# A change to a kernel

A Trainium2 kernel in raw Bass for eight cores. Each change is traced through the code before it is run; then its result is given, and at the end why.

## The inputs

From the reference program:

~~~python
kernel_name = 'mk_seq_postln_d1_jaxref_2048_d365c6'
~~~

The reference program's inputs, by name, type and shape, before any split over the cores:

~~~text
L0_attn_u: float32 [4, 4096, 2048]
L0_attn_A_factors: float32 [8, 2, 2]
L0_attn_W_b_rank: float32 [2048, 64]
L0_attn_W_b_state: float32 [64, 256]
L0_attn_W_c_rank: float32 [256, 64]
L0_attn_W_c_model: float32 [64, 2048]
L0_attn_D_vec: float32 [2048]
L0_ffn_gate_w: float32 [8192, 2048]
L0_ffn_gate_b: float32 [8192]
L0_ffn_val_w: float32 [8192, 2048]
L0_ffn_val_b: float32 [8192]
L0_ffn_out_w: float32 [2048, 8192]
L0_ffn_out_b: float32 [2048]
~~~

## The kernel

This version passes the check below. Parts that the changes do not touch are left out, as marked.

~~~python
import contextlib
import numpy as np
import ml_dtypes
import concourse.bass as bass
import concourse.mybir as mybir
from concourse.bass_utils import run_bass_kernel_spmd
F32 = mybir.dt.float32
BF16 = mybir.dt.bfloat16
FP8 = mybir.dt.float8e4
I32 = mybir.dt.int32
BF = ml_dtypes.bfloat16
AF = mybir.ActivationFunctionType
ALU = mybir.AluOpType
AX = mybir.AxisListType
NCORE = 8
TOK = 2048
DM = 2048
HID = 8192
NT = 16
NK = 16
NH = 64
NJ = 2 * NH
NA = 28
NVA = 25
NG = 4
UT = 256
NU = TOK // UT
NAB = 4
INV_D = 1.0 / DM
INV_W = 1.0 / (DM * HID)
EPS = 1e-5
MAGIC = 12582912.0
NWS = 4
NWQ = 4
NOW = 4
NHS = 3
NHQ = 20
NZ = 6
(C_EPS, C_TG, C_TGI, C_TV, C_TVI, C_TO, C_TOI, C_ISV, C_TOTG, C_TOTV,
 C_TOTO, C_ISO) = range(12)
G_, V_ = 0, 1
JOBS = [(G_, i) for i in range(NA)]
# ... lines 43 to 46 left out
VORDER = [i for m, i in JOBS if m == V_]
VAL_AT = [[] for _ in range(NJ)]
for _q in range(NH):
    VAL_AT[_q * NVA // NH].append(_q)
OWS = NA
OWQ = OWS + 50
OW_AT = [[] for _ in range(NJ + 1)]
for _q in range(NH):
    OW_AT[OWS + _q * 50 // NH].append(_q)
    OW_AT[OWQ + _q * (NJ - 1 - OWQ) // NH].append(NH + _q)
C_GXI = 16
C_MH = 32
C_S2 = 48
C_SH = 64
C_T = 80
NCOL = 112
def build_program(debug=False):
    nc = bass.Bass("TRN2", target_bir_lowering=False,
                   dynamic_dma_scratch_size=4096)
    def dram_in(name, shape, dt=F32):
        return nc.dram_tensor(name, shape, dt, kind="ExternalInput").ap()
# ... lines 68 to 70 left out
    ow_h = dram_in("ow", [NH, 128, DM])
# ... lines 72 to 82 left out
    out_h = nc.dram_tensor("out", [TOK, DM], F32, kind="ExternalOutput").ap()
    scr_kind = "ExternalOutput" if debug else "Internal"
    x1_scr = nc.dram_tensor("x1_scr", [NT, 128, DM], F32, kind=scr_kind).ap()
    sg_scr = nc.dram_tensor("sg_scr", [NA, 128, TOK], F32, kind=scr_kind).ap()
    h_scr = nc.dram_tensor("h_scr", [NH, 128, TOK], F32, kind=scr_kind).ap()
    oq_scr = nc.dram_tensor("oq_scr", [4, 4, 128, 16, 512], FP8,
                            kind=scr_kind).ap()
    ctx = contextlib.ExitStack()
    def keep(name, shape, dt=F32):
        return ctx.enter_context(nc.sbuf_tensor(name, shape, dt))
    cols = keep("cols", [128, NCOL])
    idf = keep("idf_s", [128, 128])
    idb = keep("idb_s", [128, 128], BF16)
    ones = keep("ones", [128, 128])
    acc_w = [keep("acc_g", [128, NH]), keep("acc_v", [128, NH])]
    acc_o = keep("acc_o", [128, NH])
    gbc = keep("gbc", [128, NH])
    vbc = keep("vbc", [128, NH])
    a_bc = keep("a_bc", [64, 32])
    rs = keep("rs", [128, 2])
    zs = keep("zs", [128, 16])
    junk = [keep("junk%d" % i, [128, 2048], BF16) for i in range(2)]
    p12 = contextlib.ExitStack()
    def shared(name, shape, dt=F32):
        return p12.enter_context(nc.sbuf_tensor(name, shape, dt))
    X = shared("X", [128, NK, TOK], BF16)
    srow = shared("srow", [128, TOK])
    wst = [shared("wst%d" % i, [128, DM]) for i in range(NWS)]
    ph1 = contextlib.ExitStack()
    def first(name, shape, dt=F32):
        return ph1.enter_context(nc.sbuf_tensor(name, shape, dt))
    utb = [first("utb%d" % i, [128, 8, UT]) for i in range(4)]
# ... lines 115 to 127 left out
    def second(name, shape, dt=F32):
        return ph2.enter_context(nc.sbuf_tensor(name, shape, dt))
    wq = [second("wq%d" % i, [128, NK, 128], BF16) for i in range(NWQ)]
    oqb = [second("oqb%d" % i, [128, 4, 2, 512], FP8) for i in range(2)]
    sg = [second("sg%d" % i, [128, TOK]) for i in range(2)]
    hb = [second("hb%d" % i, [128, TOK]) for i in range(2)]
    hmax = second("hmax", [128, TOK])
    habs = second("habs", [128, TOK])
    os_ = [second("os%d" % i, [128, DM]) for i in range(2)]
    ph2.close()
    p12.close()
    def third(name, shape, dt=F32):
        return ctx.enter_context(nc.sbuf_tensor(name, shape, dt))
    hq = [third("hq%d" % i, [128, 4, 512], BF16) for i in range(NHQ)]
    owb = [third("owb%d" % i, [128, 16, 512], FP8) for i in range(NOW)]
    hs = [third("hs%d" % i, [128, 4, 512]) for i in range(NHS)]
    zb = [third("zb%d" % i, [128, DM]) for i in range(NZ)]
    shrow = third("shrow", [128, TOK])
    obb = third("obb", [128, DM])
    vst = [os_[0], os_[1], hb[0], hb[1]]
    wbs = x1b[0][0:64, 0:256]
    bf0 = x1b[0][0:64, 256:512]
# ... lines 150 to 153 left out
    pA = ctx.enter_context(nc.psum_tensor("pA", [128, 2048], F32))
    pB = ctx.enter_context(nc.psum_tensor("pB", [128, 2048], F32))
    pset = [pA, pB]
# ... lines 157 to 161 left out
    def sem(name):
        return ctx.enter_context(nc.semaphore(name))
    def sems(name, n):
        return [sem("%s%d" % (name, i)) for i in range(n)]
# ... lines 166 to 173 left out
    d_ow = sems("d_ow", NOW)
    d_hs = sems("d_hs", NHS)
    d_x1 = sems("d_x1", NZ)
# ... lines 177 to 179 left out
    st_oq = sems("st_oq", 2)
    st_out = sems("st_out", NZ)
# ... lines 182 to 201 left out
    v_toto = sem("v_toto")
    v_tho = sem("v_tho")
    v_oq = sem("v_oq")
    v_mh = sem("v_mh")
    v_bch = sem("v_bch")
    v_shrow = sem("v_shrow")
    v_hs = sem("v_hs")
    v_hq = sem("v_hq")
    v_z = sem("v_z")
    v_mean = sem("v_mean")
    v_out = sem("v_out")
    a_z = sem("a_z")
    a_rs = sem("a_rs")
# ... lines 215 to 221 left out
    a_zs = sem("a_zs")
# ... lines 223 to 234 left out
    p_shrow = sem("p_shrow")
    p_ch = sem("p_ch")
    def col(i, n=1):
        return cols[:, i:i + n]
    def w_src(j):
        return (gw_h if JOBS[j][0] == G_ else vw_h)[JOBS[j][1], :, :]
    def slot_count(i, n):
        return 16 * (i // n + 1)
    NPA = NH
    def sp(e):
# ... lines 245 to 254 left out
        def load_ut(b):
            if b >= 2:
                e.wait_ge(p_y, 2 * (b - 2) + 2)
            for q in range(2):
                i = b % 2 * 2 + q
                e.dma_start(utb[i][:, :, :].rearrange("p k t -> p (k t)"),
                            ut_h[b, q, :, :]).then_inc(d_ut[i], 16)
        def store_x1(s):
            e.wait_ge(v_x1, s + 1)
            e.dma_start(x1_scr[s, :, :], x1b[s % 2][:, :]
                        ).then_inc(st_x1[s % 2], 16)
        def load_pa(j):
            if j >= NWS:
                e.wait_ge(a_abs, j - NWS + 1)
            e.dma_start(wst[j % NWS][:, :], gw_h[(j + NWS) % NH, :, :]
                        ).then_inc(d_w[j % NWS], 16)
# ... lines 271 to 280 left out
        def load_w(j):
            e.wait_ge(v_wq, j - NWS + 1)
            e.dma_start(wst[j % NWS][:, :], w_src(j)
                        ).then_inc(d_w[j % NWS], 16)
        def load_os(n):
            if n >= 2:
                if n - 2 < NH:
                    e.wait_ge(a_oa, n - 1)
                else:
                    e.wait_ge(v_oq, n - 2 - NH + 1)
            e.dma_start(os_[n % 2][:, :], ow_h[n % NH, :, :]
                        ).then_inc(d_os[n % 2], 16)
        def store_oq(b):
            e.wait_ge(v_oq, 2 * b + 2)
            r = (b % 8) * 2
            e.dma_start(
                oq_scr[:, b // 8, :, r:r + 2, :].rearrange("n p k d -> p n (k d)"),
                oqb[b % 2][:, :, :, :].rearrange("p n k d -> p n (k d)")
            ).then_inc(st_oq[b % 2], 16)
        def store_h(v):
            e.wait_ge(v_h, v + 1)
            e.dma_start(h_scr[VORDER[v], :, :], hb[v % 2][:, :]
                        ).then_inc(st_h[v % 2], 16)
        def load_vs(q):
            if q >= 4:
                e.wait_ge(a_vabs, q - 3)
            e.dma_start(vst[q % 4][:, :], vw_h[q, :, :]
                        ).then_inc(d_vs[q % 4], 16)
        def store_sg(i):
            e.wait_ge(a_silu, i + 1)
            e.dma_start(sg_scr[i, :, :], sg[i % 2][:, :]
                        ).then_inc(st_sg[i % 2], 16)
        def load_sg(k):
            if k == 0:
                e.wait_ge(st_sg[0], 16 * (NA // 2))
                e.wait_ge(st_sg[1], 16 * (NA // 2))
            else:
                e.wait_ge(v_h, VORDER.index(k - 1) + 1)
            e.dma_start(sg[1][:, :], sg_scr[k, :, :]).then_inc(d_sg, 16)
        e.wait_ge(p_y, NT)
        e.wait_ge(v_xq, NT)
        e.wait_ge(p_xt, NT)
        for i in range(2):
            e.wait_ge(st_x1[i], 16 * (NT // 2))
        for q in VAL_AT[0]:
            load_vs(q)
# ... lines 327 to 329 left out
        for j in range(NJ):
# ... lines 331 to 343 left out
            if j >= NA and JOBS[j][0] == G_ and JOBS[j][1] < 2 * NA:
                load_sg(JOBS[j][1] - NA)
            for n in OW_AT[j - 1] if j else ():
                if n > NH and n % 2 == 1:
                    store_oq(oq_due)
                    oq_due += 1
        while oq_due < NH // 2:
            store_oq(oq_due)
            oq_due += 1
        store_h(NH - 1)
        def load_x1(g, t):
            n = 4 * g + t
            if n >= NZ:
                e.wait_ge(st_out[n % NZ], 16 * (n // NZ))
            e.dma_start(zb[n % NZ][:, :], x1_scr[n, :, :]
                        ).then_inc(d_x1[n % NZ], 16)
        def load_hs(q):
            if q >= NHS:
                e.wait_ge(v_hq, q - NHS + 1)
            g, c = q // 16, q % 16
            e.dma_start(hs[q % NHS][:, :, :],
                        h_scr[4 * c:4 * c + 4, :, g * 512:(g + 1) * 512]
                        .rearrange("k p t -> p k t")
                        ).then_inc(d_hs[q % NHS], 16)
        def load_ow(w):
            if w >= NOW:
                e.wait_ge(p_ch, 4 * (w - NOW) + 4)
            e.dma_start(owb[w % NOW][:, :, :], oq_scr[(w // 4) % 4, w % 4]
                        ).then_inc(d_ow[w % NOW], 16)
        def store_out(n):
            e.wait_ge(v_out, n + 1)
            e.dma_start(out_h[n * 128:(n + 1) * 128, :], zb[n % NZ][:, :]
                        ).then_inc(st_out[n % NZ], 16)
        e.wait_ge(p_job, NJ)
        for i in range(2):
            e.wait_ge(st_h[i], 16 * (NH // 2))
            e.wait_ge(st_oq[i], 16 * (NH // 4))
        for q in range(NHS):
            load_hs(q)
        for w in range(NOW):
            load_ow(w)
        e.wait_ge(p_shrow, 1)
        e.dma_start(obb[:, :], ob_h[:, :]).then_inc(d_ob, 16)
        for t in range(4):
            load_x1(0, t)
        for q in range(NHS, 16):
            load_hs(q)
        for g in range(NG):
            for n in range(4):
                if n == 0 and g >= 1:
                    for t in range(4):
                        store_out(4 * (g - 1) + t)
                if n == 1 and g >= 1:
                    for t in range(2, 4):
                        load_x1(g, t)
                if n == 2 and g + 1 < NG:
                    for t in range(2):
                        load_x1(g + 1, t)
                for e8 in range(8):
                    w = (g * 4 + n) * 4 + e8 // 2 + NOW
                    if e8 % 2 == 0 and w < NG * 4 * 4:
                        load_ow(w)
                    if g + 1 < NG:
                        if n == 2 and e8 >= 4:
                            load_hs((g + 1) * 16 + e8 - 4)
                        if n == 3:
                            for c in range(4 + e8 * 2, min(6 + e8 * 2, 16)):
                                load_hs((g + 1) * 16 + c)
        for t in range(4):
            store_out(4 * (NG - 1) + t)
        for i in range(NZ):
            e.wait_ge(st_out[i], 16 * len(range(i, NT, NZ)))
    def pe(e):
        def turn(s):
            e.wait_ge(v_xq, s + 1)
            if s >= 1:
                e.wait_ge(v_srow, s)
            if s % 2 == 1:
                e.wait_ge(v_t2, min((s + 1) // 2 + 2, NU))
            for k in range(NK):
                e.transpose(p_tr[:, k * 128:(k + 1) * 128],
                                 xq[s % 2][:, k * 128:(k + 1) * 128],
                                 idb[:, :])
            e.transpose(p_sr, gbx[s % 2][:, :], idf[:, :]
                        ).then_inc(p_xt, 1)
        def rank(b):
            if b >= 1:
                e.wait_ge(v_t2, b)
            for kt in range(NK):
                i = b % 2 * 2 + kt // 8
                if kt % 8 == 0:
                    e.wait_ge(d_ut[i], 16 * (b // 2 + 1))
                mm = e.matmul(p_t1[0:64, 0:UT],
                              wbr[:, kt * 64:(kt + 1) * 64],
                              utb[i][:, kt % 8, :],
                              start=(kt == 0), stop=(kt == NK - 1))
            mm.then_inc(p_t1s, 1)
        def state(b):
            e.wait_ge(v_t1, b + 1)
            if b >= 2:
                e.wait_ge(v_srow, 2 * b - 3)
            e.matmul(p_t2[0:64, 0:UT], gmat[:, :], t1b[b % 2][:, :],
                     start=True, stop=True).then_inc(p_t2s, 1)
        def model(s):
# ... lines 448 to 455 left out
            for c in range(4):
# ... lines 457 to 459 left out
                for k in range(4 * c, 4 * c + 4):
                    mm = e.matmul(p_y_[:, k * 128:(k + 1) * 128],
                                  utb[b % 2 * 2 + k // 8][:, k % 8, tok],
                                  dgm[:, k, :], start=False,
                                  stop=(k == 4 * c + 3))
            mm.then_inc(p_y, 1)
        e.wait_ge(d_wbr, 16)
        rank(0)
# ... lines 468 to 475 left out
        e.matmul(p_t2[0:64, 0:64], btT[:, 64:128], wcr[:, 64:128],
                 start=False, stop=True).then_inc(p_g, 1)
        e.wait_ge(v_g, 1)
        state(0)
# ... lines 480 to 495 left out
        for j in range(NJ):
# ... lines 497 to 512 left out
            elif j == 0:
                e.wait_ge(a_z, NT)
            else:
                e.wait_ge(v_srow, NT)
            for n in range(4):
                if j == 0:
                    e.wait_ge(v_xt, 4 * n + 4)
                for k in range(NK):
                    mm = e.matmul(ps[:, n * 512:(n + 1) * 512],
                                  wq[j % NWQ][:, k, :],
                                  X[:, k, n * 512:(n + 1) * 512],
                                  start=(k == 0), stop=(k == NK - 1))
            mm.then_inc(p_job, 1)
        e.wait_ge(v_max, NH)
        for s in range(NT):
            mm = e.transpose(pA[:, s * 128:(s + 1) * 128],
                             hmax[:, s * 128:(s + 1) * 128], idf[:, :])
        mm.then_inc(p_mt, 1)
        e.wait_ge(v_bch, 1)
        for s in range(NT):
            mm = e.transpose(pB[:, s * 128:(s + 1) * 128],
                             obb[:, s * 128:(s + 1) * 128], idf[:, :])
        mm.then_inc(p_shrow, 1)
        e.wait_ge(v_shrow, 1)
        for g in range(NG):
            for n in range(4):
                d = g * 4 + n
                ps = pset[d % 2]
                if d >= 2:
                    e.wait_ge(v_z, 4 * (d - 1))
                for c in range(16):
                    q = g * 16 + c
                    w = d * 4 + c // 4
                    if c % 4 == 0:
                        e.wait_ge(d_ow[w % NOW], slot_count(w, NOW))
                    if n == 0:
                        e.wait_ge(v_hq, q + 1)
                    for k in range(4):
                        kt = c * 4 + k
                        for t in range(4):
                            mm = e.matmul(
                                ps[:, t * 512:(t + 1) * 512],
                                hq[q % NHQ][:, k, t * 128:(t + 1) * 128],
                                owb[w % NOW][:, kt % 16, :],
                                start=(kt == 0), stop=(kt == NH - 1))
                    mm.then_inc(p_ch, 1)
    def dve(e):
        e.memset(col(C_EPS), float(EPS))
        e.memset(ones[:, :], 1.0)
        e.drain()
        e.engine_nop().then_inc(v_const, 1)
        e.wait_ge(d_setup, 9 * 16)
# ... lines 565 to 590 left out
        def take_t1(b):
            e.wait_ge(p_t1s, b + 1)
            e.tensor_copy(t1b[b % 2][:, :], p_t1[0:64, 0:UT]
                          ).then_inc(v_t1, 1)
        def take_t2(b):
            e.wait_ge(p_t2s, b + 1)
            e.tensor_copy(t2b[b % 2][:, :], p_t2[0:64, 0:UT]
                          ).then_inc(v_t2, 1)
        def mean_x(s):
            e.wait_ge(a_z, s + 1)
            e.tensor_single_scalar(col(C_T + s % 2), rs[:, s % 2:s % 2 + 1],
                                   -INV_D, ALU.mult).then_inc(v_sum, 1)
        def finish_x(s):
            nm, rc = col(C_T + s % 2), col(C_T + 6 + s % 2)
# ... lines 605 to 626 left out
            e.tensor_copy(gbx[s % 2][:, :], col(C_GXI + s)
                          .to_broadcast([128, 128])).then_inc(v_xq, 1)
        def put_xt(s):
            e.wait_ge(p_xt, s + 1)
            e.tensor_copy(X[:, :, s * 128:(s + 1) * 128],
                          p_tr.rearrange("p (k t) -> p k t", t=128)
                          ).then_inc(v_xt, 1)
            e.tensor_copy(srow[:, s * 128:(s + 1) * 128], p_sr
                          ).then_inc(v_srow, 1)
# ... lines 636 to 653 left out
        def threshold(base, total):
            e.tensor_scalar(col(base), total, INV_W, 1e-5, ALU.mult, ALU.max)
            e.drain()
            e.reciprocal(col(base + 1), col(base))
            e.drain()
# ... lines 659 to 664 left out
        def value_sums():
            e.wait_ge(a_vabs, NH)
            e.tensor_reduce(col(C_TOTV), acc_w[1][:, :], AX.X, ALU.add
                            ).then_inc(v_totv, 1)
            e.wait_ge(p_totv, 1)
            threshold(C_TV, pset[NVA % 2][:, 0:1])
            e.engine_nop().then_inc(v_thv, 1)
            e.tensor_single_scalar(vbc[:, :], vbc[:, :], col(C_TVI), ALU.mult)
        e.wait_ge(st_x1[1], 16 * (NT // 2))
        e.wait_ge(st_x1[0], 16 * (NT // 2))
        e.memset(hmax[:, :], 0.0)
        def clip_w(j):
            e.wait_ge(a_wq, j + 1)
            if j >= NWQ:
                e.wait_ge(p_job, j - NWQ + 1)
            e.tensor_scalar(wq[j % NWQ][:, :, :].rearrange("p k h -> p (k h)"),
                            wst[j % NWS][:, :].bitcast(I32), 1.0, -1.0,
                            ALU.min, ALU.max).then_inc(v_wq, 1)
        def clip_ow(c):
            n, b = NH + c, c // 2
            e.wait_ge(a_oq, c + 1)
            if c % 2 == 0 and b >= 2:
                e.wait_ge(st_oq[b % 2], 16 * (b // 2))
            e.tensor_scalar(oqb[b % 2][:, :, c % 2, :],
                            os_[n % 2][:, :].bitcast(I32)
                            .rearrange("p (n d) -> p n d", d=512), 1.0, -1.0,
                            ALU.min, ALU.max, saturate=False
                            ).then_inc(v_oq, 1)
        def out_w_sums():
            e.wait_ge(a_oa, NH)
            e.tensor_reduce(col(C_TOTO), acc_o[:, :], AX.X, ALU.add
                            ).then_inc(v_toto, 1)
            e.wait_ge(p_toto, 1)
            threshold(C_TO, pset[OWQ % 2][:, 0:1])
            e.engine_nop().then_inc(v_tho, 1)
        def take_max(v):
            e.wait_ge(a_habs, v + 1)
            e.tensor_tensor(hmax[:, :], hmax[:, :], habs[:, :], ALU.max
                            ).then_inc(v_max, 1)
# ... lines 704 to 706 left out
        for j in range(NJ):
# ... lines 708 to 717 left out
                for n in OW_AT[j - 1]:
                    if n >= NH:
                        clip_ow(n - NH)
            e.wait_ge(p_job, j + 1)
            ps = pset[j % 2]
            if mat == G_:
                b = i % 2 if i < NA else 0
                if 2 <= i < NA + 2:
                    e.wait_ge(st_sg[i % 2], 16 * (i // 2))
                e.tensor_tensor(sg[b][:, :], ps[:, :], srow[:, :],
                                ALU.mult).then_inc(v_ev, 1)
            else:
                h = hb[v % 2]
# ... lines 731 to 737 left out
                else:
                    gate = sg[0]
                    e.wait_ge(a_silu, i + 1)
                e.drain()
                e.scalar_tensor_tensor(h[:, :], h[:, :], vbc[:, i:i + 1],
                                       gate[:, :], ALU.add, ALU.mult
                                       ).then_inc(v_h, 1)
                v += 1
        for n in OW_AT[NJ - 1]:
            clip_ow(n - NH)
        take_max(NH - 1)
        e.wait_ge(p_mt, 1)
        mh, s2, sh = col(C_MH, NT), col(C_S2, NT), col(C_SH, NT)
        e.tensor_reduce(mh, pA[:, :].rearrange("p (s t) -> p s t", t=128),
                        AX.X, ALU.max).then_inc(v_mh, 1)
        e.drain()
        e.tensor_scalar(mh, mh, col(C_TV), 1e-5, ALU.mult, ALU.max)
        e.drain()
        e.tensor_single_scalar(s2, mh, 1.0 / 127.0, ALU.mult)
        e.drain()
# ... lines 758 to 760 left out
        e.tensor_single_scalar(s2, s2, col(C_TO), ALU.mult)
        e.drain()
        e.tensor_copy(obb[:, :].rearrange("p (s t) -> p s t", t=128),
                      cols[:, C_SH:C_SH + NT].unsqueeze(2)
                      .to_broadcast([128, NT, 128])).then_inc(v_bch, 1)
        e.wait_ge(p_shrow, 1)
        e.tensor_copy(shrow[:, :], pB[:, :]).then_inc(v_shrow, 1)
        e.drain()
        def round_h(q):
            g = q // 16
            e.wait_ge(d_hs[q % NHS], slot_count(q, NHS))
            e.tensor_tensor(hs[q % NHS][:, :, :], hs[q % NHS][:, :, :],
                            shrow[:, g * 512:(g + 1) * 512].unsqueeze(1)
                            .to_broadcast([128, 4, 512]), ALU.mult)
            if q >= NHQ:
                old = q - NHQ
                e.wait_ge(p_ch, ((old // 16) * 4 + 3) * 16 + old % 16 + 1)
            e.drain()
            e.tensor_scalar(hq[q % NHQ][:, :, :], hs[q % NHS][:, :, :],
                            MAGIC, MAGIC, ALU.add, ALU.subtract
                            ).then_inc(v_hq, 1)
        def take_z(g, n):
            d = g * 4 + n
            for t in range(4):
                s = 4 * g + t
                zt = zb[s % NZ]
                if t == 0:
                    e.wait_ge(p_ch, 16 * (d + 1))
                if n == 0:
                    e.wait_ge(g_x1, s + 1)
                e.scalar_tensor_tensor(
                    zt[:, n * 512:(n + 1) * 512],
                    pset[d % 2][:, t * 512:(t + 1) * 512], col(C_S2 + s),
                    zt[:, n * 512:(n + 1) * 512], ALU.mult, ALU.add,
                    accum_out=zs[:, t * 4 + n:t * 4 + n + 1]
                ).then_inc(v_z, 1)
        def norm(g):
            nm = col(C_T + 12, 4)
            e.drain()
            e.tensor_reduce(nm, zs[:, :].rearrange("p (t n) -> p t n", n=4),
                            AX.X, ALU.add)
            e.drain()
            e.tensor_single_scalar(nm, nm, -INV_D, ALU.mult
                                   ).then_inc(v_mean, 1)
            for t in range(4):
                s = 4 * g + t
                zt = zb[s % NZ]
                e.wait_ge(a_zs, s + 1)
                e.tensor_scalar(zt[:, :], zt[:, :], col(C_T + 12 + t),
                                col(C_T + 20 + t), ALU.add, ALU.mult
                                ).then_inc(v_out, 1)
        for q in range(16):
            round_h(q)
        for g in range(NG):
            for n in range(4):
                if g + 1 < NG:
                    if n == 2:
                        for c in range(4):
                            round_h((g + 1) * 16 + c)
                    if n == 3:
                        for c in range(4, 16):
                            round_h((g + 1) * 16 + c)
                take_z(g, n)
            norm(g)
    def act(e):
        def rstd(out, var):
            e.drain()
            e.activation(out, var, AF.Ln, bias=col(C_EPS), scale=INV_D)
            e.drain()
            return e.activation(out, out, AF.Exp, scale=-0.5)
        e.wait_ge(v_const, 1)
        def sum_gw(j):
            e.wait_ge(d_w[j % NWS], slot_count(j, NWS))
            if j >= 2:
                e.wait_ge(a_abs, j - 1)
            e.activation(junk[j % 2][:, :], wst[j % NWS][:, :], AF.Abs,
                         accum_out=acc_w[0][:, j:j + 1]).then_inc(a_abs, 1)
        for s in range(NT):
            sum_gw(NAB * s)
# ... lines 840 to 842 left out
            e.activation(ub[s % 2][:, :], p_y_[:, :], AF.Identity,
                         accum_out=rs[:, s % 2:s % 2 + 1]).then_inc(a_z, 1)
            for j in range(NAB * s + 1, NAB * s + NAB):
                sum_gw(j)
# ... lines 847 to 850 left out
            e.activation(junk[0][:, :], ub[s % 2][:, :], AF.Square,
                         bias=col(C_T + s % 2), accum_out=var)
            rstd(col(C_T + 6 + s % 2), var).then_inc(a_rs, 1)
        e.wait_ge(v_thg, 1)
        def round_w(j):
            inv = C_TGI if JOBS[j][0] == G_ else C_TVI
            if JOBS[j] == (V_, NA):
                e.wait_ge(v_thv, 1)
            e.wait_ge(d_w[j % NWS], slot_count(NPA + j - NWS, NWS))
            e.activation(wst[j % NWS][:, :].bitcast(I32), wst[j % NWS][:, :],
                         AF.Identity, scale=col(inv)).then_inc(a_wq, 1)
        def sum_ow(n):
            e.wait_ge(d_os[n % 2], slot_count(n, 2))
            if n < 2:
                e.wait_ge(a_vabs, NH)
            else:
                e.wait_ge(a_oa, n - 1)
            e.activation(junk[n % 2][:, :], os_[n % 2][:, :], AF.Abs,
                         accum_out=acc_o[:, n:n + 1]).then_inc(a_oa, 1)
        def round_ow(n):
            c = n - NH
            e.wait_ge(d_os[n % 2], slot_count(n, 2))
            if c == 0:
                e.wait_ge(v_tho, 1)
            e.activation(os_[n % 2][:, :].bitcast(I32), os_[n % 2][:, :],
                         AF.Identity, scale=col(C_TOI)).then_inc(a_oq, 1)
# ... lines 877 to 879 left out
        for j in range(NJ):
            if j + 3 < NJ:
                round_w(j + 3)
            for q in VAL_AT[j]:
                e.wait_ge(d_vs[q % 4], slot_count(q, 4))
                if q < 2:
                    e.wait_ge(a_abs, NPA)
                    e.wait_ge(a_rs, NT)
                else:
                    e.wait_ge(a_vabs, q - 1)
# ... lines 890 to 898 left out
            if mat == G_:
                b = i % 2 if i < NA else 0
                e.wait_ge(v_ev, j + 1)
                e.activation(sg[b][:, :], sg[b][:, :], AF.Silu,
                             bias=gbc[:, i:i + 1], scale=col(C_TG)
                             ).then_inc(a_silu, 1)
            else:
                e.wait_ge(v_h, v + 1)
                if v >= 1:
                    e.wait_ge(v_max, v)
                e.activation(habs[:, :], hb[v % 2][:, :], AF.Abs
                             ).then_inc(a_habs, 1)
                v += 1
        for g in range(NG):
            e.wait_ge(v_mean, g + 1)
            for t in range(4):
                s = 4 * g + t
                var = col(C_T + 16 + t)
                if s < 2:
                    e.wait_ge(v_oq, NH)
                else:
                    e.wait_ge(a_zs, s - 1)
                e.activation(junk[s % 2][:, :], zb[s % NZ][:, :], AF.Square,
                             bias=col(C_T + 12 + t), accum_out=var)
                rstd(col(C_T + 20 + t), var).then_inc(a_zs, 1)
    def pool(e):
        e.wait_ge(d_ob, 16)
        for s in range(NT):
            e.wait_ge(d_x1[s % NZ], slot_count(s, NZ))
            e.tensor_tensor(zb[s % NZ][:, :], zb[s % NZ][:, :], obb[:, :],
                            ALU.add).then_inc(g_x1, 1)
    with nc.Block() as block:
        @block.sync
        def _(eng):
            sp(eng)
        @block.tensor
        def _(eng):
            pe(eng)
        @block.vector
        def _(eng):
            dve(eng)
        @block.scalar
        def _(eng):
            act(eng)
        @block.gpsimd
        def _(eng):
            pool(eng)
    ctx.close()
    return nc
_NC_CACHE = None
def kernel(L0_attn_u, L0_attn_A_factors, L0_attn_W_b_rank, L0_attn_W_b_state,
# ... lines 950 to 953 left out
    def f32(x):
        return np.asarray(x, dtype=np.float32)
    def c(x):
        return np.ascontiguousarray(x)
    u = c(f32(L0_attn_u).reshape(-1, DM))
    def hid_tiles(w):
        return c(w.reshape(NH, 128, NK, 128).transpose(0, 3, 2, 1)
                 .reshape(NH, 128, DM))
    shared = dict(
        gw=hid_tiles(f32(L0_ffn_gate_w)),
        vw=hid_tiles(f32(L0_ffn_val_w)),
        ow=c(f32(L0_ffn_out_w).T).reshape(NH, 128, DM),
        gb=c(f32(L0_ffn_gate_b).reshape(NH, 128).T),
        vb=c(f32(L0_ffn_val_b).reshape(NH, 128).T),
# ... lines 968 to 980 left out
    if _NC_CACHE is None:
        _NC_CACHE = build_program()
# ... lines 983 to 987 left out
        in_maps.append(dict(ut=ut, **shared))
# ... lines 989 to 993 left out
~~~

## The check

Each version is built for the chip and then run in the instruction-level simulator with its race detector on. The run must end, and the outputs must be finite and agree with the reference within bounds. A version can fail by a data race, a semaphore race, a deadlock, NaN or inf, wrong values, a read of memory that it has not written, or a refusal by the build. The simulator fills memory that was never written with NaN and refuses most reads of bytes that still belong to an earlier tile. The race detector takes semaphore waits and drains, with what follows from them, as order. Queue order serves between TensorE's matmuls and transposes, except in the row-tile case below; on another engine it does not order a compute instruction's write after an earlier compute instruction's read, whatever the distance. It also counts as data races, when nothing orders them, two engines on one PSUM bank and 32-partition quadrant, reads included; two matmuls from different row tiles of one tiling mode into one bank and quadrant; and two Pool instructions in which different Q7 cores both read or both write the same 16 partitions, the cores being counted from each operand's start partition. A wait on an engine's compute instruction covers its earlier compute instructions. Most reads of SBUF or PSUM bytes last written under another tensor's name are refused, padding included.

## Change 1, to the kernel above

~~~diff
--- before.py
+++ after.py
@@ -6,6 +6,7 @@
 from concourse.bass_utils import run_bass_kernel_spmd
 F32 = mybir.dt.float32
 BF16 = mybir.dt.bfloat16
+F16 = mybir.dt.float16
 FP8 = mybir.dt.float8e4
 I32 = mybir.dt.int32
 BF = ml_dtypes.bfloat16
@@ -32,10 +33,9 @@
 MAGIC = 12582912.0
 NWS = 4
 NWQ = 4
-NOW = 4
+NOW = 3
 NHS = 3
-NHQ = 20
-NZ = 6
+NZ = 4
 (C_EPS, C_TG, C_TGI, C_TV, C_TVI, C_TO, C_TOI, C_ISV, C_TOTG, C_TOTV,
  C_TOTO, C_ISO) = range(12)
 G_, V_ = 0, 1
@@ -54,6 +54,43 @@
 for _q in range(NH):
     OW_AT[OWS + _q * 50 // NH].append(_q)
     OW_AT[OWQ + _q * (NJ - 1 - OWQ) // NH].append(NH + _q)
+B11, B21, T2, T1, T3, B22, T4, B12 = range(8)
+PRODUCTS = ["A11", "A12", "S2", "S1", "S3", "S4", "A22"]
+NPR = len(PRODUCTS)
+RAW = ("A11", "A12", "A21", "A22")
+FIRST = ([("A11", i) for i in range(8)] + [("A12", i) for i in range(8)])
+for _c in range(4):
+    FIRST += [("A21", 2 * _c), ("A21", 2 * _c + 1), ("A22", 2 * _c),
+              ("A22", 2 * _c + 1), ("S1", _c), ("S2", _c)]
+RAW8 = range(8)
+SUM4 = range(4)
+LATER = [[("A11", i) for i in RAW8], [("A12", i) for i in RAW8],
+         [("A21", i) for i in RAW8], [("A22", i) for i in RAW8],
+         [("S1", i) for i in SUM4] + [("S3", i) for i in SUM4],
+         [("S2", i) for i in SUM4], [("S4", i) for i in SUM4]]
+SLOTS = {}
+for _g in range(NG):
+    for _p in range(NPR):
+        SLOTS[_g, _p] = ([(_g + 1, q, i) for q, i in LATER[_p]]
+                         if _g + 1 < NG else [])
+SLOTS[0, 2] = [(0, "S3", i) for i in SUM4] + SLOTS[0, 0]
+SLOTS[0, 3] = [(0, "S4", i) for i in SUM4] + SLOTS[0, 1]
+SLOTS[0, 5] = SLOTS[0, 3][0:0] + [(1, "A22", i) for i in RAW8]
+SLOTS[0, 4] = [(1, "A21", i) for i in RAW8]
+SLOTS[0, 6] = [(1, q, i) for q in ("S1", "S3", "S2", "S4") for i in SUM4]
+SLOTS[0, 0], SLOTS[0, 1] = [], []
+STEPS = [(0, q, i) for q, i in FIRST]
+for _g in range(NG):
+    for _p in range(NPR):
+        STEPS += SLOTS[_g, _p]
+MADE = {step: n + 1 for n, step in enumerate(STEPS)}
+RAWS = [step for step in STEPS if step[1] in RAW]
+HOME = [dict(A11=0, A12=1, S2=2, S1=3, A21=4, S3=4, S4=5, A22=6, F=7)]
+for _g in range(1, NG):
+    _h = HOME[-1]
+    HOME.append(dict(A11=_h["F"], A12=_h["A11"], A21=_h["A12"], S3=_h["A12"],
+                     A22=_h["S2"], S1=_h["S1"], S2=_h["S3"], S4=_h["S4"],
+                     F=_h["A22"]))
 C_GXI = 16
 C_MH = 32
 C_S2 = 48
@@ -85,7 +122,7 @@
     x1_scr = nc.dram_tensor("x1_scr", [NT, 128, DM], F32, kind=scr_kind).ap()
     sg_scr = nc.dram_tensor("sg_scr", [NA, 128, TOK], F32, kind=scr_kind).ap()
     h_scr = nc.dram_tensor("h_scr", [NH, 128, TOK], F32, kind=scr_kind).ap()
-    oq_scr = nc.dram_tensor("oq_scr", [4, 4, 128, 16, 512], FP8,
+    oq_scr = nc.dram_tensor("oq_scr", [NPR, 4, 128, 8, 1024], FP8,
                             kind=scr_kind).ap()
     ctx = contextlib.ExitStack()
     def keep(name, shape, dt=F32):
@@ -101,13 +138,14 @@
     a_bc = keep("a_bc", [64, 32])
     rs = keep("rs", [128, 2])
     zs = keep("zs", [128, 16])
-    junk = [keep("junk%d" % i, [128, 2048], BF16) for i in range(2)]
+    junk0 = keep("junk0", [128, 2048], BF16)
     p12 = contextlib.ExitStack()
     def shared(name, shape, dt=F32):
         return p12.enter_context(nc.sbuf_tensor(name, shape, dt))
     X = shared("X", [128, NK, TOK], BF16)
     srow = shared("srow", [128, TOK])
     wst = [shared("wst%d" % i, [128, DM]) for i in range(NWS)]
+    junk = [junk0, shared("junk1", [128, 2048], BF16)]
     ph1 = contextlib.ExitStack()
     def first(name, shape, dt=F32):
         return ph1.enter_context(nc.sbuf_tensor(name, shape, dt))
@@ -128,7 +166,7 @@
     def second(name, shape, dt=F32):
         return ph2.enter_context(nc.sbuf_tensor(name, shape, dt))
     wq = [second("wq%d" % i, [128, NK, 128], BF16) for i in range(NWQ)]
-    oqb = [second("oqb%d" % i, [128, 4, 2, 512], FP8) for i in range(2)]
+    oqb = [second("oqb%d" % i, [128, 8, 1024], FP8) for i in range(2)]
     sg = [second("sg%d" % i, [128, TOK]) for i in range(2)]
     hb = [second("hb%d" % i, [128, TOK]) for i in range(2)]
     hmax = second("hmax", [128, TOK])
@@ -138,9 +176,9 @@
     p12.close()
     def third(name, shape, dt=F32):
         return ctx.enter_context(nc.sbuf_tensor(name, shape, dt))
-    hq = [third("hq%d" % i, [128, 4, 512], BF16) for i in range(NHQ)]
-    owb = [third("owb%d" % i, [128, 16, 512], FP8) for i in range(NOW)]
-    hs = [third("hs%d" % i, [128, 4, 512]) for i in range(NHS)]
+    hq = [third("hq%d" % i, [128, 32, 256], F16) for i in range(8)]
+    owb = [third("owb%d" % i, [128, 8, 1024], FP8) for i in range(NOW)]
+    hs = [third("hs%d" % i, [128, 4, 256]) for i in range(NHS)]
     zb = [third("zb%d" % i, [128, DM]) for i in range(NZ)]
     shrow = third("shrow", [128, TOK])
     obb = third("obb", [128, DM])
@@ -202,6 +240,7 @@
     v_toto = sem("v_toto")
     v_tho = sem("v_tho")
     v_oq = sem("v_oq")
+    v_ot = sem("v_ot")
     v_mh = sem("v_mh")
     v_bch = sem("v_bch")
     v_shrow = sem("v_shrow")
@@ -238,6 +277,8 @@
         return cols[:, i:i + n]
     def w_src(j):
         return (gw_h if JOBS[j][0] == G_ else vw_h)[JOBS[j][1], :, :]
+    def ow_row(c):
+        return c // 2 + 32 * (c % 2)
     def slot_count(i, n):
         return 16 * (i // n + 1)
     NPA = NH
@@ -288,15 +329,14 @@
                     e.wait_ge(a_oa, n - 1)
                 else:
                     e.wait_ge(v_oq, n - 2 - NH + 1)
-            e.dma_start(os_[n % 2][:, :], ow_h[n % NH, :, :]
+            row = n if n < NH else ow_row(n - NH)
+            e.dma_start(os_[n % 2][:, :], ow_h[row, :, :]
                         ).then_inc(d_os[n % 2], 16)
         def store_oq(b):
-            e.wait_ge(v_oq, 2 * b + 2)
-            r = (b % 8) * 2
+            e.wait_ge(v_ot, b + 1)
             e.dma_start(
-                oq_scr[:, b // 8, :, r:r + 2, :].rearrange("n p k d -> p n (k d)"),
-                oqb[b % 2][:, :, :, :].rearrange("p n k d -> p n (k d)")
-            ).then_inc(st_oq[b % 2], 16)
+                oq_scr[:, b // 8, :, b % 8, :].rearrange("q p d -> p q d"),
+                oqb[b % 2][:, 0:NPR, :]).then_inc(st_oq[b % 2], 16)
         def store_h(v):
             e.wait_ge(v_h, v + 1)
             e.dma_start(h_scr[VORDER[v], :, :], hb[v % 2][:, :]
@@ -351,66 +391,71 @@
             store_oq(oq_due)
             oq_due += 1
         store_h(NH - 1)
-        def load_x1(g, t):
-            n = 4 * g + t
-            if n >= NZ:
-                e.wait_ge(st_out[n % NZ], 16 * (n // NZ))
-            e.dma_start(zb[n % NZ][:, :], x1_scr[n, :, :]
-                        ).then_inc(d_x1[n % NZ], 16)
-        def load_hs(q):
-            if q >= NHS:
-                e.wait_ge(v_hq, q - NHS + 1)
-            g, c = q // 16, q % 16
-            e.dma_start(hs[q % NHS][:, :, :],
-                        h_scr[4 * c:4 * c + 4, :, g * 512:(g + 1) * 512]
+        def load_x1(s):
+            if s >= NZ:
+                e.wait_ge(st_out[s % NZ], 16 * (s // NZ))
+            e.dma_start(zb[s % NZ][:, :], x1_scr[s, :, :]
+                        ).then_inc(d_x1[s % NZ], 16)
+        def load_hs(r):
+            g, quad, i = RAWS[r]
+            if r >= NHS:
+                e.wait_ge(v_hq, MADE[RAWS[r - NHS]])
+            k = 32 * (quad[2] == "2") + 4 * i
+            t = 512 * g + 256 * (quad[1] == "2")
+            e.dma_start(hs[r % NHS][:, :, :],
+                        h_scr[k:k + 4, :, t:t + 256]
                         .rearrange("k p t -> p k t")
-                        ).then_inc(d_hs[q % NHS], 16)
+                        ).then_inc(d_hs[r % NHS], 16)
         def load_ow(w):
             if w >= NOW:
-                e.wait_ge(p_ch, 4 * (w - NOW) + 4)
-            e.dma_start(owb[w % NOW][:, :, :], oq_scr[(w // 4) % 4, w % 4]
+                e.wait_ge(p_ch, w - NOW + 1)
+            e.dma_start(owb[w % NOW][:, :, :], oq_scr[w // 4 % NPR, w % 4]
                         ).then_inc(d_ow[w % NOW], 16)
-        def store_out(n):
-            e.wait_ge(v_out, n + 1)
-            e.dma_start(out_h[n * 128:(n + 1) * 128, :], zb[n % NZ][:, :]
-                        ).then_inc(st_out[n % NZ], 16)
+        def store_out(s):
+            e.wait_ge(v_out, s + 1)
+            e.dma_start(out_h[s * 128:(s + 1) * 128, :], zb[s % NZ][:, :]
+                        ).then_inc(st_out[s % NZ], 16)
         e.wait_ge(p_job, NJ)
         for i in range(2):
             e.wait_ge(st_h[i], 16 * (NH // 2))
             e.wait_ge(st_oq[i], 16 * (NH // 4))
-        for q in range(NHS):
-            load_hs(q)
+        due = 0
+        while due < NHS:
+            load_hs(due)
+            due += 1
         for w in range(NOW):
             load_ow(w)
         e.wait_ge(p_shrow, 1)
         e.dma_start(obb[:, :], ob_h[:, :]).then_inc(d_ob, 16)
-        for t in range(4):
-            load_x1(0, t)
-        for q in range(NHS, 16):
-            load_hs(q)
+        for s in range(4):
+            load_x1(s)
+        ow_due = NOW
+        while due < 32:
+            load_hs(due)
+            due += 1
+            if due >= 16 and due % 4 == 0 and due < 32:
+                load_ow(ow_due)
+                ow_due += 1
         for g in range(NG):
-            for n in range(4):
-                if n == 0 and g >= 1:
-                    for t in range(4):
-                        store_out(4 * (g - 1) + t)
-                if n == 1 and g >= 1:
-                    for t in range(2, 4):
-                        load_x1(g, t)
-                if n == 2 and g + 1 < NG:
-                    for t in range(2):
-                        load_x1(g + 1, t)
-                for e8 in range(8):
-                    w = (g * 4 + n) * 4 + e8 // 2 + NOW
-                    if e8 % 2 == 0 and w < NG * 4 * 4:
+            for p in range(NPR):
+                raw = [x for x in SLOTS[g, p] if x[1] in RAW]
+                for c in range(4):
+                    for _ in raw[2 * c:2 * c + 2]:
+                        load_hs(due)
+                        due += 1
+                    w = (g * NPR + p) * 4 + c + NOW
+                    if ow_due <= w < NG * NPR * 4:
                         load_ow(w)
-                    if g + 1 < NG:
-                        if n == 2 and e8 >= 4:
-                            load_hs((g + 1) * 16 + e8 - 4)
-                        if n == 3:
-                            for c in range(4 + e8 * 2, min(6 + e8 * 2, 16)):
-                                load_hs((g + 1) * 16 + c)
-        for t in range(4):
-            store_out(4 * (NG - 1) + t)
+                    if p == 6 and c >= 2:
+                        store_out(4 * g + c - 2)
+                    if p == 0 and c >= 2 and g >= 1:
+                        load_x1(4 * g + c - 2)
+                    if p == 1 and c < 2 and g >= 1:
+                        store_out(4 * g - 2 + c)
+                    if p == 1 and c >= 2 and g >= 1:
+                        load_x1(4 * g + c)
+        for s in range(NT - 2, NT):
+            store_out(s)
         for i in range(NZ):
             e.wait_ge(st_out[i], 16 * len(range(i, NT, NZ)))
     def pe(e):
@@ -535,26 +580,31 @@
         mm.then_inc(p_shrow, 1)
         e.wait_ge(v_shrow, 1)
         for g in range(NG):
-            for n in range(4):
-                d = g * 4 + n
+            for p, quad in enumerate(PRODUCTS):
+                d = g * NPR + p
                 ps = pset[d % 2]
                 if d >= 2:
-                    e.wait_ge(v_z, 4 * (d - 1))
-                for c in range(16):
-                    q = g * 16 + c
-                    w = d * 4 + c // 4
-                    if c % 4 == 0:
-                        e.wait_ge(d_ow[w % NOW], slot_count(w, NOW))
-                    if n == 0:
-                        e.wait_ge(v_hq, q + 1)
-                    for k in range(4):
-                        kt = c * 4 + k
-                        for t in range(4):
-                            mm = e.matmul(
-                                ps[:, t * 512:(t + 1) * 512],
-                                hq[q % NHQ][:, k, t * 128:(t + 1) * 128],
-                                owb[w % NOW][:, kt % 16, :],
-                                start=(kt == 0), stop=(kt == NH - 1))
+                    e.wait_ge(v_z, d - 1)
+                fresh = quad in ("A11", "A12", "S1")
+                a = hq[HOME[g][quad]]
+                for c in range(4):
+                    w = d * 4 + c
+                    e.wait_ge(d_ow[w % NOW], slot_count(w, NOW))
+                    if quad in RAW:
+                        e.wait_ge(v_hq, MADE[g, quad, 2 * c + 1])
+                    else:
+                        e.wait_ge(v_hq, MADE[g, quad, c])
+                    for k in range(8):
+                        for t in range(2):
+                            for n in range(2):
+                                at = t * 1024 + n * 512
+                                mm = e.matmul(
+                                    ps[:, at:at + 512],
+                                    a[:, 8 * c + k, t * 128:(t + 1) * 128],
+                                    owb[w % NOW][:, k, n * 512:(n + 1) * 512],
+                                    start=fresh and c == 0 and k == 0,
+                                    stop=c == 3 and k == 7,
+                                    skip_group_check=not fresh)
                     mm.then_inc(p_ch, 1)
     def dve(e):
         e.memset(col(C_EPS), float(EPS))
@@ -685,11 +735,24 @@
             e.wait_ge(a_oq, c + 1)
             if c % 2 == 0 and b >= 2:
                 e.wait_ge(st_oq[b % 2], 16 * (b // 2))
-            e.tensor_scalar(oqb[b % 2][:, :, c % 2, :],
+            slots = slice(0, 8, 7) if c % 2 == 0 else slice(1, 6, 4)
+            e.tensor_scalar(oqb[b % 2][:, slots, :],
                             os_[n % 2][:, :].bitcast(I32)
-                            .rearrange("p (n d) -> p n d", d=512), 1.0, -1.0,
+                            .rearrange("p (n d) -> p n d", d=1024), 1.0, -1.0,
                             ALU.min, ALU.max, saturate=False
                             ).then_inc(v_oq, 1)
+        def combine_ow(b):
+            def minus(out, x, y):
+                return e.tensor_tensor(
+                    oqb[b % 2][:, out, :], oqb[b % 2][:, x, :],
+                    oqb[b % 2][:, y, :], ALU.subtract, saturate=False)
+            e.drain()
+            minus(T1, B12, B11)
+            minus(T3, B22, B12)
+            e.drain()
+            minus(T2, B22, T1)
+            e.drain()
+            minus(T4, B21, T2).then_inc(v_ot, 1)
         def out_w_sums():
             e.wait_ge(a_oa, NH)
             e.tensor_reduce(col(C_TOTO), acc_o[:, :], AX.X, ALU.add
@@ -718,6 +781,8 @@
                 for n in OW_AT[j - 1]:
                     if n >= NH:
                         clip_ow(n - NH)
+                        if n % 2 == 1:
+                            combine_ow((n - NH) // 2)
             e.wait_ge(p_job, j + 1)
             ps = pset[j % 2]
             if mat == G_:
@@ -745,6 +810,8 @@
                 v += 1
         for n in OW_AT[NJ - 1]:
             clip_ow(n - NH)
+            if n % 2 == 1:
+                combine_ow((n - NH) // 2)
         take_max(NH - 1)
         e.wait_ge(p_mt, 1)
         mh, s2, sh = col(C_MH, NT), col(C_S2, NT), col(C_SH, NT)
@@ -766,62 +833,86 @@
         e.wait_ge(p_shrow, 1)
         e.tensor_copy(shrow[:, :], pB[:, :]).then_inc(v_shrow, 1)
         e.drain()
-        def round_h(q):
-            g = q // 16
-            e.wait_ge(d_hs[q % NHS], slot_count(q, NHS))
-            e.tensor_tensor(hs[q % NHS][:, :, :], hs[q % NHS][:, :, :],
-                            shrow[:, g * 512:(g + 1) * 512].unsqueeze(1)
-                            .to_broadcast([128, 4, 512]), ALU.mult)
-            if q >= NHQ:
-                old = q - NHQ
-                e.wait_ge(p_ch, ((old // 16) * 4 + 3) * 16 + old % 16 + 1)
-            e.drain()
-            e.tensor_scalar(hq[q % NHQ][:, :, :], hs[q % NHS][:, :, :],
-                            MAGIC, MAGIC, ALU.add, ALU.subtract
-                            ).then_inc(v_hq, 1)
-        def take_z(g, n):
-            d = g * 4 + n
-            for t in range(4):
-                s = 4 * g + t
-                zt = zb[s % NZ]
-                if t == 0:
-                    e.wait_ge(p_ch, 16 * (d + 1))
-                if n == 0:
+        def make(step):
+            g, quad, i = step
+            at = HOME[g]
+            if quad in RAW:
+                r = RAWS.index(step)
+                t = 512 * g + 256 * (quad[1] == "2")
+                x = hs[r % NHS][:, :, :]
+                e.wait_ge(d_hs[r % NHS], slot_count(r, NHS))
+                e.tensor_tensor(x, x, shrow[:, t:t + 256].unsqueeze(1)
+                                .to_broadcast([128, 4, 256]), ALU.mult)
+                e.drain()
+                e.tensor_scalar(hq[at[quad]][:, 4 * i:4 * i + 4, :], x,
+                                MAGIC, MAGIC, ALU.add, ALU.subtract
+                                ).then_inc(v_hq, 1)
+            else:
+                one, other, op = {"S1": ("A21", "A22", ALU.add),
+                                  "S2": ("S1", "A11", ALU.subtract),
+                                  "S3": ("A11", "A21", ALU.subtract),
+                                  "S4": ("A12", "S2", ALU.subtract)}[quad]
+                k = slice(8 * i, 8 * i + 8)
+                e.drain()
+                e.tensor_tensor(hq[at[quad]][:, k, :], hq[at[one]][:, k, :],
+                                hq[at[other]][:, k, :], op
+                                ).then_inc(v_hq, 1)
+        TARGET = [(0, 0), (0, 0), (0, 1), (1, 1), (1, 1), (0, 1), (1, 0)]
+        def take_z(g, p):
+            half, dh = TARGET[p]
+            d = g * NPR + p
+            e.wait_ge(p_ch, 4 * (d + 1))
+            for t in range(2):
+                s = 4 * g + 2 * half + t
+                if p in (0, 3):
                     e.wait_ge(g_x1, s + 1)
-                e.scalar_tensor_tensor(
-                    zt[:, n * 512:(n + 1) * 512],
-                    pset[d % 2][:, t * 512:(t + 1) * 512], col(C_S2 + s),
-                    zt[:, n * 512:(n + 1) * 512], ALU.mult, ALU.add,
-                    accum_out=zs[:, t * 4 + n:t * 4 + n + 1]
-                ).then_inc(v_z, 1)
-        def norm(g):
-            nm = col(C_T + 12, 4)
-            e.drain()
-            e.tensor_reduce(nm, zs[:, :].rearrange("p (t n) -> p t n", n=4),
+                z = zb[s % NZ][:, dh * 1024:(dh + 1) * 1024]
+                n = g % 2 * 8 + (2 * half + t) * 2 + dh
+                op = e.scalar_tensor_tensor(
+                    z, pset[d % 2][:, t * 1024:(t + 1) * 1024],
+                    col(C_S2 + s), z, ALU.mult, ALU.add,
+                    accum_out=zs[:, n:n + 1])
+            op.then_inc(v_z, 1)
+        def mean_z(g, half):
+            nm = col(C_T + 12 + 2 * half, 2)
+            n = g % 2 * 8 + half * 4
+            e.drain()
+            e.tensor_reduce(nm, zs[:, n:n + 4]
+                            .rearrange("p (t n) -> p t n", n=2),
                             AX.X, ALU.add)
             e.drain()
             e.tensor_single_scalar(nm, nm, -INV_D, ALU.mult
                                    ).then_inc(v_mean, 1)
-            for t in range(4):
+        def norm(g, half):
+            for t in range(2 * half, 2 * half + 2):
                 s = 4 * g + t
                 zt = zb[s % NZ]
                 e.wait_ge(a_zs, s + 1)
                 e.tensor_scalar(zt[:, :], zt[:, :], col(C_T + 12 + t),
                                 col(C_T + 20 + t), ALU.add, ALU.mult
                                 ).then_inc(v_out, 1)
-        for q in range(16):
-            round_h(q)
+        for n, step in enumerate(STEPS[:len(FIRST)]):
+            make(step)
+            if n == len(FIRST) - 13:
+                take_z(0, 0)
         for g in range(NG):
-            for n in range(4):
-                if g + 1 < NG:
-                    if n == 2:
-                        for c in range(4):
-                            round_h((g + 1) * 16 + c)
-                    if n == 3:
-                        for c in range(4, 16):
-                            round_h((g + 1) * 16 + c)
-                take_z(g, n)
-            norm(g)
+            for p in range(NPR):
+                if p >= 1 and (g, p) != (0, 1):
+                    take_z(g, p - 1)
+                if p == 0 and g >= 1:
+                    take_z(g - 1, 6)
+                    mean_z(g - 1, 1)
+                if p == 6:
+                    mean_z(g, 0)
+                for step in SLOTS[g, p]:
+                    make(step)
+                if p == 0 and g >= 1:
+                    norm(g - 1, 1)
+                if p == 6:
+                    norm(g, 0)
+        take_z(NG - 1, 6)
+        mean_z(NG - 1, 1)
+        norm(NG - 1, 1)
     def act(e):
         def rstd(out, var):
             e.drain()
@@ -909,18 +1000,18 @@
                 e.activation(habs[:, :], hb[v % 2][:, :], AF.Abs
                              ).then_inc(a_habs, 1)
                 v += 1
-        for g in range(NG):
-            e.wait_ge(v_mean, g + 1)
-            for t in range(4):
-                s = 4 * g + t
-                var = col(C_T + 16 + t)
-                if s < 2:
-                    e.wait_ge(v_oq, NH)
-                else:
-                    e.wait_ge(a_zs, s - 1)
-                e.activation(junk[s % 2][:, :], zb[s % NZ][:, :], AF.Square,
-                             bias=col(C_T + 12 + t), accum_out=var)
-                rstd(col(C_T + 20 + t), var).then_inc(a_zs, 1)
+        for s in range(NT):
+            t = s % 4
+            if s % 2 == 0:
+                e.wait_ge(v_mean, s // 2 + 1)
+            var = col(C_T + 16 + t)
+            if s < 1:
+                e.wait_ge(v_oq, NH)
+            else:
+                e.wait_ge(a_zs, s)
+            e.activation(junk0[:, :], zb[s % NZ][:, :], AF.Square,
+                         bias=col(C_T + 12 + t), accum_out=var)
+            rstd(col(C_T + 20 + t), var).then_inc(a_zs, 1)
     def pool(e):
         e.wait_ge(d_ob, 16)
         for s in range(NT):
~~~

### Trace

1. Hunks in order.
 - Constants: F16; NOW 4 to 3; NHQ gone; NZ 6 to 4; schedule tables PRODUCTS, FIRST, SLOTS, STEPS, MADE, HOME.
 - `oq_scr` becomes [7,4,128,8,1024]; `junk1` moves into the `shared` region; `oqb` doubles to 8 KiB; hq is eight fp16 buffers of 16 KiB; hs is 4 KiB each.
 - New semaphore v_ot; `ow_row` reorders the second out-weight pass; `store_oq` waits on v_ot.
 - SP: the load and store loops of the last phase are rewritten.
 - PE: seven products per group on pset[d % 2], some with start=False.
 - DVE: `clip_ow` slots, `combine_ow`, `make`, `take_z(g, p)`, `mean_z`, `norm` by halves.
 - ACT: the Square loop uses `junk0` alone.

2. Algebra. T1=B12-B11, T2=B22-T1, T3=B22-B12, T4=B21-T2; S1=A21+A22, S2=S1-A11, S3=A11-A21, S4=A12-S2. Even set of a group: A11B11, then +S2T2, +S3T3, +A22T4. Odd set: A12B21, then fresh S1T1, then +S4B22. TARGET adds A11B11 and A12B21 to C11, U2 and S1T1+S4B22 to C12, S1T1 and U3 to C22, and the last one to C21. These are the right Winograd sums. Activations stay within about 4·127=508, exact in fp16; weights stay within ±4, exact in fp8. `accum_out` is overwritten on the second visit to a tile, which leaves the final sum in zs, provided the two visits are ordered.

3. Out weights. `slice(0, 8, 7)` names slots 0 and 7 (B11, B12), `slice(1, 6, 4)` names 1 and 5 (B21, B22); `ow_row` gives row c//2 for even c and 32 + c//2 for odd c. Drains separate T1, T2 and T4. `store_oq(b)` waits v_ot b+1 and the next overwrite waits st_oq. The ordering here holds.

4. Space, in bytes. Phase three: hq 131072, owb 24576, hs 12288, zb 32768, shrow 8192, obb 8192, together 217088. The kept tensors: 448+512+256+512+768+512+128+8+64=3208, plus junk0 4096. Total 224392, or 24 more with rs padded. The Trainium skill gives 224 KiB active, 229376; less the kernel's own 4096 of DMA scratch, 225280. It fits by under 900 bytes. Phase two is 204 KiB plus about 7 KiB.

5. Are bytes under a new name exposed to an old reader? Counting from the start of X: hs lies at 152-164 KiB, over sg1 and hb0. SP waits v_h 64 through `store_h(NH - 1)`, then st_h. The ACT Abs that reads hb0 for v=62 is followed by take_max(62), whose place lies in left-out lines. No guess is made there. owb lies over oqb and sg, behind st_oq and v_h; zb and obb are loaded after p_shrow.

6. PE reads against DVE rewrites of hq. SLOTS[0,2] writes A11 of group 1 to buffer 7, which is free. SLOTS[0,3] writes A12 of group 1 to buffer 0, the old A11: S3 and S2 are already made and take_z(0,2) has waited p_ch 12. SLOTS[0,4] writes buffer 1 after take_z(0,3); SLOTS[0,5] writes buffer 2 after product 2. In a middle trip, SLOTS[1,0] writes buffer 6, A22 of group 0, after take_z(0,6). In each case `take_z` supplies the PE wait and `make` supplies a drain.

7. Could the first phase hang? FIRST has 40 steps and take_z(0,0) comes after index 27. By then 24 raws are made; SP has issued load_ow(3) at due=16, so p_ch 4 is reachable. SP's four extra loads are 3 to 6, the last waiting p_ch 4, and loop loads continue from 7. The norm of half 0 in p=6 waits only on ACT. No cycle appears.

8. PSUM sets. PE before product d waits `e.wait_ge(v_z, d - 1)`, that is takes 0 to d-2, so the same set has been read before accumulation resumes. PE and DVE are therefore on different sets, and the accumulating matmuls follow a start over the same four banks. Closed by that wait.

9. Same-engine order of `take_z`. Its instruction reads and writes z in place: `z, pset..., col(C_S2 + s), z, ALU.mult, ALU.add`. Products 0 and 1 share target (0,0), products 3 and 4 share (1,1). The second must read what the first wrote, and `take_z` contains no drain. What stands between?
 - Group 0: take_z(0,0) is followed by 12 further steps of FIRST, all with drains. Products 3 and 4 have SLOTS[0,4] between, eight raws with drains.
 - Groups 1 and 2: SLOTS[g,1] holds eight A12 raws and SLOTS[g,4] eight S steps, again with drains.
 - Group 3: `if _g + 1 < NG else []` makes every SLOTS[3,p] empty. At p=1 DVE runs take_z(3,0); at p=2 it runs take_z(3,1). Nothing else is issued in between.

10. Does a wait close group 3? take_z(3,1) has d=22 and waits `p_ch >= 92`, the end of product 22. PE began product 22 after v_z ≥ 21, which covers takes 0 to 20. take_z(3,0) is take 21, whose increment makes v_z 22. So the wait does not imply its completion. `g_x1` is waited on only for p in (0, 3), and Pool does not depend on take 21. On SP, the load_ow calls for product 22 wait p_ch, and the store_out calls at p=1 wait v_out from norm(2,1), which precedes take 21; none depends on take 21. The chain is open: the read of zb[0] columns 0 to 1023 (s=12), and likewise zb[1], follows its write with neither drain nor semaphore. The zs column is also written twice.

11. The Trainium skill states that the VectorE pipeline flush does not make a same-engine read after write safe without a semaphore, though one intervening instruction was measured to remove the stale read. Here one instruction (t=1) does intervene, so silicon may give right values; the check's detector takes only waits and drains as order, and neither is present. take_z(3,3) and take_z(3,4), d=24 and 25, repeat the case: product 25 waited v_z 24, takes 0 to 23. Takes 23 and 26 on (0,1) are ordered, since product 26 waited v_z 25.

12. Remaining places: `mean_z` begins with a drain; `norm` waits a_zs; ACT orders its reuse of junk0 by `e.wait_ge(a_zs, s)`. zb reuse waits st_out, then d_x1 and g_x1.

13. Weighing. Values, space and liveness hold on the printed lines. The pair in the last group, takes 21 and 22 in place on the same z with no drain between, is present on every schedule. The forecast is a data race reported on zb (or zs) in group 3, with the hidden reader of hb0 only a lesser doubt of the same class.

Verdict before the run: it fails with a data race (chance of passing: 8 in 100).

### Result

The version failed with a data race.

~~~text
RaceCondition: Single-core race (core 0)
READ(zb0) without proper synchronization with prior op WRITE(zb0) which is DVE instruction #1217, but this READ is only synchronized with DVE instructions through #1214.
Prior Instruction I-17549 : DVE TensorScalarPtr out=[dt.float32@zb0_set:[[2048, 128], [1, 1024]], dt.float32@zs_set+8:[[16, 128], [1, 1]]] in=[dt.float32@pB_set:[[2048, 128], [1, 1024]], dt.float32@cols_set+60:[[112, 128], [1, 1]], dt.float32@zb0_set:[[2048, 128], [1, 1024]]] op0=AluOpType.mult reverse0=False op1=AluOpType.add reverse1=False apply_transpose=False is_tensor_scalar_addr=False is_scalar_tensor_tensor=True is_tensor_tensor_scan=False negate_second_output=False 
Current Instruction I-17553 : DVE TensorScalarPtr out=[dt.float32@zb0_set:[[2048, 128], [1, 1024]], dt.float32@zs_set+8:[[16, 128], [1, 1]]] in=[dt.float32@pA_set:[[2048, 128], [1, 1024]], dt.float32@cols_set+60:[[112, 128], [1, 1]], dt.float32@zb0_set:[[2048, 128], [1, 1024]]] op0=AluOpType.mult reverse0=False op1=AluOpType.add reverse1=False apply_transpose=False is_tensor_scalar_addr=False is_scalar_tensor_tensor=True is_tensor_tensor_scan=False negate_second_output=False 
~~~

## Trying a fix

Steps 9 and 10 found this fault. Prior #1217 is take_z(3,0), take 21, from pB; the current instruction is take_z(3,1), take 22, from pA. Both use zb0 and zs+8, and DVE order reaches only #1214. A drain inside `take_z` also mends takes 24 and 25.

~~~diff
--- before.py
+++ after.py
@@ -863,4 +863,5 @@
             d = g * NPR + p
             e.wait_ge(p_ch, 4 * (d + 1))
+            e.drain()
             for t in range(2):
                 s = 4 * g + 2 * half + t
~~~

The drain completes every earlier DVE write before `take_z` reads z or rewrites zs, so takes 21 and 22, and takes 24 and 25, are ordered. It adds no bytes, no semaphore count and no wait on another engine. The reported pair lies in the last group, so most of the kernel had run before it. What remains is a later fault in the final norms, or output values outside the bounds. Chance of passing: 88 in 100.

The patched version passed the check.

The pass confirms that ordering the takes was enough, for takes 24 and 25 as well as for the pair the message named; it shows nothing of a chip, since the patched version was not run on one. The drain cures the fault and keeps the whole change. It also runs in takes that already had order, where it is not needed. No other printed place calls for the same mend.

## Why change 1 failed

The check's statement decides the case: between VectorE instructions only semaphore waits and drains, with what follows from them, count as order, and issue order does not.

In the original kernel `take_z` updated each 512-column slice of a tile once, one slice for each n, so no take read what another take had written.

On a chip, the skill page measured that one intervening VectorE op removes such a stale read, and the t=1 op of the earlier take intervenes. Likely only the checker objects, though that measurement is no guarantee.

The trace in hindsight. Steps 9 and 10 decided it, and both hold: the empty SLOTS of group 3, then a wait that does not reach the earlier take's increment. Step 5 left the late ACT reader of hb0 open because the place of `take_max(62)` is left out; the patched version changes nothing there and passes, so the checker has no complaint. Its pass likewise settles space, liveness and values for the check. The second pair, in step 11, was not named by the message; the patched version has a drain between its two takes too.

To carry over. When a change makes one VectorE instruction read or rewrite what an earlier one wrote, as in two updates of one slice in place, find between them a drain, or a wait that covers the earlier one, in every trip, especially the last, where prefetch work that supplied the drains has run out.
